# A change to a kernel

A Trainium2 kernel in raw Bass. Each change is traced through the code before it is run; then its result is given, and at the end why.

## The inputs

From the reference program:

~~~python
kernel_name = 'mk_gnn_preln_d4_gnn_r32_9c6296'
~~~

The reference program's inputs, by name, type and shape:

~~~text
x: float32 [3125, 128]
src: int32 [50000]
dst: int32 [50000]
edge_attr_16: float32 [50000, 16]
edge_attr_4: float32 [50000, 4]
edge_attr_8: float32 [50000, 8]
node_type_4: int32 [3125]
L1_gnn_W1: float32 [160, 128]
L1_gnn_b1: float32 [128]
L1_gnn_W2: float32 [128, 128]
L1_gnn_b2: float32 [128]
L2_gnn_W_l: float32 [128, 128]
L2_gnn_b_l: float32 [128]
L2_gnn_W_r: float32 [128, 128]
L2_gnn_b_r: float32 [128]
L2_gnn_att: float32 [4, 32]
L2_gnn_bias: float32 [128]
L3_gnn_W_up_s: float32 [32, 32]
L3_gnn_W_up_v: float32 [32, 32]
L3_gnn_W_r1: float32 [8, 8]
L3_gnn_W_r2: float32 [8, 128]
L3_gnn_W_dn_s: float32 [64, 64]
L3_gnn_W_dn_v: float32 [64, 32]
L3_gnn_W_sk_s: float32 [4, 32, 64]
L3_gnn_W_sk_v: float32 [4, 32, 32]
~~~

## The kernel

This version passes the check below. Parts that the changes do not touch are left out, as marked.

~~~python
from contextlib import ExitStack
import concourse.bass as bass
from concourse import mybir
F32 = mybir.dt.float32
BF16 = mybir.dt.bfloat16
I32 = mybir.dt.int32
F32R = mybir.dt.float32r
ALU = mybir.AluOpType
ACT = mybir.ActivationFunctionType
AX = mybir.AxisListType.X
P = 128
NODES, D = 3125, 128
EDGES = 50000
NBLK = -(-NODES // P)
NPAD = NBLK * P
NT = -(-EDGES // P)
NV = NT + NBLK - 1
VB = 5
NB = NV // VB
DEPTH = 3
SB = 4
NS = -(-NV // SB)
# ... lines 23 to 26 left out
VG = -(-NV // P)
VW = VG * P
HEADS, C = 4, 32
N_ATTR = 16 + 4 + 8
LAYERS = 3
SPECIES = 4
CH = 6
ROWS = 18 + 4 + 8
SH, RAD = 18, 22
# ... lines 36 to 42 left out
OUTW = 160
# ... lines 44 to 46 left out
SUBS = NPAD // SUBW
# ... lines 48 to 53 left out
NVA = NT + SUBS - 1
AV = 7
AB = -(-NVA // AV)
GA = -(-(NVA + 1) // P)
KEYS = NBLK * SUBW
BANKS = 8
ROOM_BIT = 3 * AV
HOTS = 20
RING = 3
ABLK = NBLK * P
HW = D + 2
SA = 17
GRP = 7
NSRC = 448
LA = GRP * SA
LW = LA
# ... lines 70 to 76 stand in the diff
assert GRP * NSRC >= NODES and all((s * 73 + 36) >> 11 == s * SUBW // NSRC for s in range(SUBS))
assert NB * VB == NV and (NB - PEEL) % DEPTH == 0 and AV <= BANKS - 1 and AB * AV < GA * P and SLOTS % 2 == 0 and NVA == NT + SUBS - 1 and SPAN * P <= 4096 and SUBS % PER_BLK == 0 and OBLK == 2 and OVER < P
def gnn_program(nc, x, edge_ids, last_dst, edge_attrs, species, w1a, w1b, b1, w2, row_params, wlr, wup,
                wr1, wr2, wdn_a, wdn_b, wsk, out):
    ctx = ExitStack()
    with ctx:
        def sb(name, shape, dt=F32):
            return ctx.enter_context(nc.sbuf_tensor(name, shape, dt))
        def sem(name):
            return ctx.enter_context(nc.semaphore(name))
        def dram(name, shape, dt=F32):
            return nc.dram_tensor(name, shape, dt).ap()
        group_table = dram("group_table", [4 * P, NSRC])
# ... lines 90 to 96 stand in the diff
        block_of_visit = dram("block_of_visit", [VG, P], I32)
        X = sb("X", [P, NBLK, D])
        SIZES = {}
        def place(name, shape, dt=F32):
            SIZES[name] = (sum(SIZES[n][1] for n in SIZES), -(-(shape[1] * shape[2] * shape[3] if len(shape) == 4 else shape[1] * shape[2] if len(shape) == 3 else shape[1]) // 8) * 8)
            return sb(name, shape, dt)
        ALL_W = 44208
        with nc.sbuf_tensor("ALL_R", [P, ALL_W], F32R) as ALL_R:
            pass
        HB = place("HB", [P, NBLK * HW])
        H = HB[:, 0:NBLK * D].rearrange("p (b d) -> p b d", b=NBLK)
        HT_AT = NV * 8 + NPAD + 136
        RX = place("RX", [P, HT_AT + 2 * NV * HEADS + 80])
        HT = (RX, HT_AT)
        with nc.sbuf_tensor("HOT_R", [P, 2 * VB * NSRC], F32R) as HOT_R:
            pass
        SCR = place("SCR", [P, 7688])
        AT = place("AT", [P, ROWS, NV + 1])
        EI = place("EI", [P, 5, VW])
# ... lines 116 to 118 left out
        G = place("G", [P, DEPTH, VB, D])
# ... lines 120 to 124 left out
        sum_words = low_sums[0:1, 0, 0:NS].bitcast(I32)
        node_of_row = sb("node_of_row", [P, OBLK, NBLK])
        jumps = sb("jumps", [P, OVER])
        src_idx = sb("src_idx", [P, NV + 1], I32)
# ... lines 129 to 159 left out
        PS = ctx.enter_context(nc.psum_tensor("PS", [P, 8, 512], F32))
        PSF = PS[:, :, :].rearrange("p a b -> p (a b)")
        def view(t, offset, dims, parts=P, dt=None):
            t, at = t if isinstance(t, tuple) else (t, 0)
            width = 1
            for n in t.shape[1:]:
                width *= n
            return bass.AP(t, offset + at, [[width, parts]] + [list(d) for d in dims])
        def adj(slot):
            return lambda c, m: exact((RX, slot * ABLK + c * m), [[1, m]])
# ... lines 170 to 174 left out
        PART1_AT = SH * (NV + 1)
        IN_AT = (ROWS * (NV + 1) - PART1_AT) // D - NBLK
        assert HIGH0_AT + NPAD <= 7680 and (NBLK - IN_AT) * D + OBLK * 2 * HW <= 4 * NT + 600
# ... lines 178 to 185 left out
        def sel_tile(m):
            return EI, m % SEL_RING * P
        def exact(at, dims, parts=P):
            tensor, offset = at
            name = [n for n, u in (("HB", HB), ("RX", RX), ("SCR", SCR), ("AT", AT), ("EI", EI), ("G", G), ("begins", begins)) if u is tensor][0]
            return bass.AP(ALL_R, SIZES[name][0] + offset, [[ALL_W, parts]] + [list(d) for d in dims])
# ... lines 192 to 206 left out
        assert 2 * NT + 602 + AB * BANK_W <= 4 * NT + 600 and (HOTS - 16) * KEYS // 2 <= 2 * NT + 602 and BANK_W % 4 == 0
        WIDE = (RING * PER_BLK + OVER) * SUBW
        KEY_AT = 22 * (NV + 1)
        assert NBLK * WIDE <= SIZES["RX"][1] + NPAD + 1280 and ROWS * (NV + 1) - KEY_AT >= 16 * KEYS // 2
        assert all((m * 171 >> 12) == m // (RING * PER_BLK) for m in range(SUBS))
        def wide(at, n):
            return exact((RX, 0), [[WIDE, NBLK], [1, 64 * SUBW]])[:, :, bass.ds(at, n)]
        IDS_AT = NPAD + 340
        def built_ids(g):
            return view(RX, IDS_AT + g * 3 * P, [[1, 3 * P]]).bitcast(I32)
        def key_rows(g):
            return view(G, g * 2 * P, [[1, 2 * P]])
# ... lines 219 to 221 left out
        def src_hot(v):
            return view(G, v % HOTS * P // 2, [[1, P // 2]]).bitcast(BF16)
# ... lines 224 to 227 left out
        for i in range(LAYERS):
            nodes = list(range(NBLK)) if i % 2 else list(range(NBLK - 1, -1, -1))
            for b in list(range(NBLK, SBLK)) + nodes:
# ... lines 231 to 239 left out
                slot = holds.index(b)
                used[slot] = n
                STEPS.append((i, b, slot, fetch, last))
# ... lines 243 to 247 left out
        assert sum(BATCH_OF, []) == list(range(NB))
# ... lines 249 to 252 left out
        HTF = view(HT, 0, [[1, NPAD]])
        MS_AT = NV * HEADS
        hid = view(RX, 0, [[1, NPAD]])
# ... lines 256 to 258 left out
        SUMS = (SCR, NPAD)
        assert 2 * NSRC + LA <= 1280
# ... lines 261 to 275 left out
        def fill_copy(f):
            g, j = FILLS[f]
            n = 1 if j == 1 else 4
            if j < 2:
                w = P
                dst = view(EI, 4 * j * VW + g * P, [[VW, n], [1, w]])
            else:
                w = min(P, NV + 1 - g * P)
                row = (0, 4, 8, 12, SH)[j - 2]
                dst = view(AT, row * (NV + 1) + g * P, [[NV + 1, n], [1, w]])
            return dst, view(PS, fill_bank(f) * 512, [[P, n], [1, w]])
        FETCH_RING = 3
        hot_fetches = lambda i: len(range(i, NB, FETCH_RING)) if i < FETCH_RING else 0
        SPARE_AT = RING * ABLK
        assert SPARE_AT + NSRC <= SIZES["RX"][1]
        def hot_fetched(k):
            return exact((RX, SPARE_AT), [[1, NSRC]]) if k % FETCH_RING == 2 else hot_src(k % FETCH_RING, 3)
        def hot_src(p, q):
            return HOT_R[:, (p * VB + q) * NSRC:(p * VB + q + 1) * NSRC]
        OHD_AT = 0
        PARTS3_AT = OHD_AT + 2 * VB * P // 2
        HIGH_AT = PARTS3_AT + 2 * VB * 24
        LOW_AT = HIGH_AT + VB * SA
        LEFT_AT = LOW_AT + VB * SA
        GROUP_AT = LEFT_AT + VB * 16
        GROUPED_AT = GROUP_AT + VB * GRP
        assert GROUPED_AT <= DEPTH * VB * (D + P) - 4 * VB * LA
        def grouped(p, j):
            return GROUPED_R[:, (2 * p + j) * VB * LA:(2 * p + j + 1) * VB * LA]
        def OHD(p):
            return view(G, OHD_AT + p * VB * P // 2, [[1, VB * P // 2]]).bitcast(BF16).rearrange("p (v n) -> p v n", v=VB)
        def attr_parts(p):
# ... lines 308 to 326 stand in the diff
        DIF_AT, ARG_AT, FACTOR_AT = KEEP_AT + 8, KEEP_AT + 12, KEEP_AT + 16
        CARRY_AT = 7200
        assert FACTOR_AT + HEADS <= CARRY_AT and CARRY_AT + 2 * P <= SH * (NV + 1)
        PRE_AT, SUF_AT, SIDE_AT, STATIC_AT = 512, 1024, 1536, 1792
        ROW_W = NV + 1
        assert STATIC_AT + 3 * ROW_W <= NBLK * HW
        SCAN_AT = RADIAL_AT + RG * P
        assert SCAN_AT + 4 * ROW_W <= 7688
        DENS, Z_PS = NPAD, 7 * 512
        assert DENS + 8 * NBLK <= Z_PS
        STARTS = [g * P + p0 for g, p0, _ in GROUPS]
        SIZE = [min(SB, NV - SB * j) for j in range(NS)]
        GROUP_OF = [max(i for i in range(len(GROUPS)) if STARTS[i] <= SB * j) for j in range(NS)]
        FIRST_SUM = [GROUP_OF.index(i) for i in range(len(GROUPS))]
        RATED = [-(-(g * P + p1) // SB) for g, p0, p1 in GROUPS]
        assert all(v % SB == 0 for v in STARTS)
        SUM_STEPS = []
        for j, i in enumerate(GROUP_OF):
            k = RATED[i] + 6
            if j:
                here = SUM_STEPS[-1]
                full = SUM_STEPS.count(here) >= (3 if here >= NS else 2 if here % 4 == 3 else 1)
                k = max(k, here + (1 if full or GROUP_OF[j - 1] != i else 0))
            SUM_STEPS.append(k)
        N_STEPS = SUM_STEPS[-1] + 2
        assert all(SUM_STEPS[FIRST_SUM[i]] < RATED[i + 1] + 5 for i in range(len(GROUPS) - 1))
        sums_at = lambda k: [j for j in range(NS) if SUM_STEPS[j] == k]
        group_at = lambda k, d: [i for i in range(len(GROUPS)) if RATED[i] + 1 + d == k]
        def rows_of(t, first, n, offset, dims):
            t, at = t if isinstance(t, tuple) else (t, 0)
            width = 1
# ... lines 358 to 371 stand in the diff
        carry = lambda i, at, n: view(AT, CARRY_AT + i * P + at, [[1, n]], 4)
        M_AT = 0
        C_AT = DEPTH * VB * MSG
        T_AT = C_AT + VB * C
        U_AT = T_AT + 3 * VB * C
        CH_AT = U_AT + VB * C
        W_AT = CH_AT + DEPTH * P
        AC_AT = NBLK * OUTW
        SKIP_AT = SPECIES_AT + NPAD
        HM_AT = SKIP_AT + SPECIES * OUTW
        assert HM_AT + 2 * SPECIES * 2 * P <= SH * (NV + 1)
        SKIP_STEP = 3
        assert SKIP_STEP * (NBLK + 1) < NB - DEPTH
        KEPT = 20
        def skip_sum(b):
            return view(AT, (SH + 4) * (NV + 1) + b * OUTW, [[1, OUTW]]) if b < KEPT else view(HB, (b - KEPT) * OUTW, [[1, OUTW]])
        assert KEPT * OUTW <= (ROWS - SH - 4) * (NV + 1)
# ... lines 389 to 391 left out
        def s(name):
            if name not in S:
                S[name] = sem(name)
            return S[name]
# ... lines 396 to 406 left out
        def load_all(eng):
# ... lines 408 to 410 left out
            eng.dma_start(rows_s[:], row_params.partition_broadcast(P)).then_inc(s("weights_loaded"), 16)
# ... lines 412 to 417 left out
        def _(sp):
# ... lines 419 to 425 left out
            sp.dma_start(rowi[:, 2 * NT:2 * NT + VW], block_of_visit.rearrange("g v -> (g v)").rearrange("(o n) -> o n", o=1)).then_inc(s("blocks_in"), 16)
# ... lines 427 to 432 left out
            for g in range(VG):
                sp.dma_start(dst_in_block[g * P * P:(g + 1) * P * P].rearrange("(p n) -> p n", p=P),
# ... lines 435 to 438 left out
            sp.dma_start(vector_rows, view(AT, (SH + 1) * (NV + 1), [[1, 3 * (NV + 1)]])).then_inc(s("vectors_moved"), 16)
            sp.wait_ge(s("stores_planned"), 1)
            for b in range(SBLK):
                copied = sp.value_load(store_words[0:1, b:b + 1], min_val=PER_BLK // 2, max_val=SLOTS // 2) if b < NBLK else SLOTS // 2
                sp.wait_ge(s("pair_copied"), copied)
                at = b % RING * P if b < NBLK else (RING + b - NBLK) * P
                m = ROWS_OF[b]
                sp.dma_start(adjacency[b][:, 0:NBLK * m].rearrange("p (c n) -> p c n", c=NBLK), wide(at, m).bitcast(F32)).then_inc(s(f"block_moved{b % RING}"), 16)
            for r in range(RING):
                sp.wait_ge(s(f"block_moved{r}"), 16 * stored(r))
            sp.wait_ge(s("vectors_moved"), 16)
            for n, (i, b, slot, fetch, last) in enumerate(STEPS):
                if n == 2 * SBLK + RING + 1:
                    sp.wait_ge(s("block_updated"), 2 * NBLK)
                    sp.dma_start(view(AT, (SH + 1) * (NV + 1), [[1, 3 * (NV + 1)]]), vector_rows).then_inc(s("vectors_moved"), 16)
                if fetch:
                    sp.wait_ge(s("block_summed"), last + 1)
# ... lines 456 to 467 stand in the diff
            for i in range(2):
                src = XL
                for c in range(CHUNKS):
                    sp.wait_ge(s("table_ready"), CHUNKS * i + c + 1)
                    sp.dma_start(tables[i][c * CB * P:(c + 1) * CB * P, :].rearrange("(b p) d -> p b d", p=P),
# ... lines 473 to 506 stand in the diff
                            sp.wait_ge(s("conv_weights_made"), k - DEPTH + 1)
                        sp.dma_start(bc(SCR, CH_AT + p * P, [[1, P]], 8 * VB),
                                     radial_hidden[bass.ds(k * 8 * VB, 8 * VB), :]).then_inc(s(f"hidden_back{p}"), 16)
                    batches(sp, load_hidden)
            for piece_no, (b0, b1) in enumerate(END_PARTS):
                b1 = min(b1, NBLK - 1)
                sp.wait_ge(s("result_ready"), piece_no + 1)
                sp.dma_start(out[b0 * P:b1 * P, :].rearrange("(b p) d -> p b d", p=P), X[:, b0:b1, :]).then_inc(s("out_written"), 16)
            sp.dma_start(out[(NBLK - 1) * P:NODES, :], X[0:NODES - (NBLK - 1) * P, NBLK - 1, :]).then_inc(s("out_written"), 16)
            sp.wait_ge(s("out_written"), 16 * (len(END_PARTS) + 1))
            sp.wait_ge(s("table_written"), written(2))
        @block.gpsimd
        def _(pool):
            pool.memset(X[:, NBLK - 1, :], 0.0).then_inc(s("constants_made"), 1)
            pool.iota(iota_i[:], pattern=[[1, P]], base=0, channel_multiplier=0).then_inc(s("constants_made"), 1)
# ... lines 522 to 534 left out
            for g in range(GA):
                at = bass.IndirectOffsetOnAxis(ap=stvi[:, g:g + 1], axis=0)
                pool.indirect_dma_start(built_ids(g), None, edge_ids, at).then_inc(s("built_ids_in"), 16)
            pool.wait_ge(s("tiles_found"), 1)
            for g in range(VG):
                at = bass.IndirectOffsetOnAxis(ap=tvi[:, g:g + 1], axis=0)
                pool.indirect_dma_start(id_rows(g), None, edge_ids, at).then_inc(s("ids_in"), 16)
            for g in range(VG):
                at = bass.IndirectOffsetOnAxis(ap=tvi[:, g:g + 1], axis=0)
# ... lines 544 to 546 left out
                pool.indirect_dma_start(view(SCR, (g % 2) * N_ATTR * P, [[1, N_ATTR * P]]), None, edge_attrs, at).then_inc(s(f"attrs_in{g % 2}"), 16)
            pool.memset(wr1_s[:], 0.0).then_inc(s("radial_zeroed"), 1)
            pool.wait_ge(s("idx_made"), 1)
            for i in range(2):
                pool.wait_ge(s(f"radial_rows_stored{i}"), 32)
            for c in range(4):
                pool.tensor_scalar(view(SCR, HIGH0_AT + c * NSRC, [[1, NSRC]]), iota_h[:, 0:NSRC], bv[:, c:c + 1], None, ALU.is_equal).then_inc(s("groups_made"), 1)
            pool.wait_ge(s("groups_made"), 4)
            pool.dma_start(group_table.rearrange("(c p) n -> p c n", p=P), view(SCR, HIGH0_AT, [[NSRC, 4], [1, NSRC]])).then_inc(s("groups_stored"), 16)
            pool.wait_ge(s("groups_stored"), 16)
            for r in range(RING):
                pool.wait_ge(s(f"block_moved{r}"), 16 * stored(r))
            pool.wait_ge(s("block_summed"), FIRST)
            for k in range(NB):
                if k >= FETCH_RING:
                    pool.wait_ge(s("attrs_summed"), k - FETCH_RING + 1)
                at = view(EI, 2 * VW + VB * k + 3, [[1, 1]]).bitcast(I32)
# ... lines 564 to 577 stand in the diff
                pool.wait_ge(s("table_written"), written(i + 1))
                def gather(k, p, m):
                    if late(k, DEPTH):
                        pool.wait_ge(s("messages_ready"), k - DEPTH + 1)
                    for q in range(VB):
                        pool.indirect_dma_start(G[:, p, q, :], None, tables[i],
                                                bass.IndirectOffsetOnAxis(ap=src_idx[:, VB * k + q:VB * k + q + 1], axis=0)
                                                ).then_inc(s(f"{name}_gathered{p}"), 16)
                batches(pool, gather)
        @block.scalar
        def _(act):
            load_all(act)
            def deviation(n):
                act.wait_ge(s("var_ready"), n + 1)
                act.activation(small[:, 4, :], small[:, 3, :], ACT.Sqrt).then_inc(s("std_ready"), 1)
            def norm_part(n):
# ... lines 594 to 628 left out
            def dst_hot(k):
# ... lines 630 to 633 left out
                for q in range(VB):
                    ins = act.activation(OHD(p)[:, q], iota[:], ACT.Abs, bias=view(EI, 3 * VW + VB * k + q, [[1, 1]]), scale=-1.0)
                ins = act.activation(hot_src(p, VB - 1), iota_h[:, 0:NSRC], ACT.Abs, bias=view(EI, 2 * VW + VB * k + VB - 1, [[1, 1]]), scale=-1.0)
# ... lines 637 to 696 left out
            def sum_one_hot(j):
                v, n = SB * j, SIZE[j]
                if j >= DEPTH:
                    act.wait_ge(s("sum_done"), j - DEPTH + 1)
                hot = OHS(j)
                for q in range(n):
                    ins = act.activation(hot[:, q], iota[:], ACT.Abs, bias=view(EI, 3 * VW + v + q, [[1, 1]]), scale=-1.0)
# ... lines 704 to 707 left out
                if j >= 2:
                    act.wait_ge(s("sum_done"), j - 1)
# ... lines 710 to 714 left out
            for k in range(N_STEPS):
                if 1 <= k <= RG // 2:
                    act.wait_ge(s("hidden_pre_made"), k)
                    act.activation(view(SCR, RADIAL_AT + (k - 1) * 256, [[1, 256]]), PS[:, 5, 0:256], ACT.Silu,
# ... lines 719 to 723 left out
                for j in sums_at(k):
# ... lines 725 to 744 left out
            def weights_and_hot(k, p):
# ... lines 746 to 749 left out
                for q in range(VB):
                    ins = act.activation(OH[:, p, q, :], iota[:], ACT.Abs, bias=view(EI, 3 * VW + VB * k + q, [[1, 1]]), scale=-1.0)
                ins.then_inc(s("conv_distance"), 1)
                b = k // SKIP_STEP - 1
                if k % SKIP_STEP == 1 and 0 <= b < NBLK:
                    act.wait_ge(s("skip_made"), b + 1)
                    act.activation(skip_sum(b), PS[:, 7, 0:OUTW], ACT.Copy, scale=0.5 * 32.0 ** -0.5).then_inc(s("skip_copied"), 1)
# ... lines 757 to 761 left out
            def gate_part(piece_no):
                b0, b1 = END_PARTS[piece_no]
                gates = view(SCR, b0 * OUTW, [[OUTW, b1 - b0], [1, 64]])
# ... lines 765 to 776 left out
        def _(dve):
# ... lines 778 to 902 left out
            keys_of = lambda i: view(G, i * P, [[2 * P, GA], [1, P]])
# ... lines 904 to 950 left out
            dve.tensor_copy(view(EI, 2 * VW + 3, [[VB, NB]]).bitcast(I32), view(EI, 2 * VW + 3, [[VB, NB]]))
            dve.tensor_copy(src_idx[:], EI[:, 0, 0:NV + 1]).then_inc(s("idx_made"), 1)
            dve.wait_ge(s("constants_made"), 8)
            def one_hot(dst, kind, k):
                return dve.tensor_tensor(dst, view(iota, 0, [[0, VB], [1, P]]), view(EI, kind * VW + VB * k, [[1, VB], [0, P]]), ALU.is_equal)
# ... lines 956 to 991 left out
            def attr_batch(k):
# ... lines 993 to 996 left out
                member = view(G, GROUP_AT, [[GRP, VB], [1, GRP], [0, SA]])
                part16 = lambda j: attr_parts(p)[:, :, j * 16:(j + 1) * 16]
                left = view(G, LEFT_AT, [[16, VB], [1, 16]])
                half = lambda at: view(G, at, [[SA, VB], [1, SA]])
                by_group = lambda at: view(G, at, [[SA, VB], [0, GRP], [1, SA]])
                into = lambda j: grouped(p, j).rearrange("p (v g a) -> p v g a", v=VB, g=GRP)
                def src_hot_of(q):
                    return dve.tensor_scalar(hot_src(p, q), iota_h[:, 0:NSRC], view(EI, 2 * VW + VB * k + q, [[1, 1]]), None, ALU.is_equal)
                dve.tensor_tensor(view(G, GROUP_AT, [[GRP, VB], [1, GRP]]), view(iota, 0, [[0, VB], [1, GRP]]),
                                  view(EI, VW + VB * k, [[1, VB], [0, GRP]]), ALU.is_equal)
# ... lines 1007 to 1133 left out
            done(dve.tensor_tensor(H[:], H[:], view(rows_s, D, [[0, NBLK], [1, D]]), ALU.mult))
            done(dve.tensor_reduce(self_score[:], H[:].rearrange("p b (h c) -> p b h c", h=HEADS), AX, ALU.add))
            def hot_by_dst(k):
                w = SIZE[k] * P
                dve.wait_ge(s(f"near_in{k % DEPTH}"), 16 * (k // DEPTH + 1))
                if k >= DEPTH:
                    dve.wait_ge(s("z_made"), k - DEPTH + 1)
                dve.tensor_scalar(view(OH, k % DEPTH * VB * P, [[1, w]]), near(k % DEPTH)[:, 0:w], tv[:, 0, 0:1], None, ALU.is_equal).then_inc(s("z_hot"), 1)
            def begin(g):
                if g == 0:
                    done(dve.memset(begins[:, 0:VG * HEADS * P + 1], -BIG))
                inner = view(begins, g * HEADS * P + 1, [[P, HEADS], [1, P - 1]])
                done(dve.tensor_tensor(inner, view(dst_rows, (3 * g + 1) * P + 1, [[0, HEADS], [1, P - 1]]),
                                       view(dst_rows, (3 * g + 1) * P, [[0, HEADS], [1, P - 1]]), ALU.not_equal))
                done(dve.tensor_scalar(inner, inner, -BIG, None, ALU.mult))
            leaky = []
# ... lines 1150 to 1161 stand in the diff
                    rows = z(k - 1, [[D, n1], [1, D]])
                    weighted = mark(dve.tensor_tensor(rows, rows, view(rows_s, D, [[0, n1], [1, D]]), ALU.mult))
                for d, piece in enumerate((scan_visits, carry_over, take_carries, below_maxima, place_maxima)):
                    for i in group_at(k, d):
                        piece(i)
                if k < NS:
                    dve.wait_ge(s("z_read"), k + 1)
                    rows = z(k, [[1, n * D]])
                    leaky.append(mark(dve.scalar_tensor_tensor(rows, rows, 0.2, rows, ALU.mult, ALU.max)))
                if 1 <= k <= NS:
                    dve.wait_ge(s("dve_step"), weighted)
                    dve.tensor_reduce(view(HT, SB * HEADS * (k - 1), [[1, n1 * HEADS]]), z(k - 1, [[C, n1 * HEADS], [1, C]]), AX, ALU.add).then_inc(s("scored"), 1)
            def list_ends():
                for g in range(VG):
                    dve.tensor_copy(view(HB, SIDE_AT + g * 4, [[1, 4]]), view(dst_rows, g * 3 * P + P, [[0, 4]]))
                    ins = dve.tensor_copy(view(HB, SIDE_AT + (VG + g) * 4, [[1, 4]]), view(dst_rows, g * 3 * P + 2 * P - 1, [[0, 4]]))
# ... lines 1178 to 1202 left out
            def pack_words():
                dve.wait_ge(s("blocks_in"), 32)
                at = SPECIES_AT + NPAD + SPECIES * OUTW
                word = sum_words[0:1, 0:NS]
                shifted = view(AT, at + VW, [[1, NS]], 1).bitcast(I32)
                block = lambda q: view(AT, at + q, [[SB, NS]], 1).bitcast(I32)
                done(dve.tensor_copy(word, block(0)))
                for q in range(1, SB):
# ... lines 1211 to 1213 left out
            def scan_visits(i):
# ... lines 1215 to 1219 left out
                dve.tensor_tensor(masked, rows_of(PS, p0, n, Z_PS, [[P, HEADS], [1, P]]),
# ... lines 1221 to 1246 left out
            def take_carries(i):
# ... lines 1248 to 1250 left out
                dve.tensor_copy(rows_of(HT, p0, n, END_AT + 8, [[1, 8]]), rows_of(PS, p0, n, Z_PS, [[1, 8]])).then_inc(s("turned_read"), 1)
# ... lines 1252 to 1259 left out
            def below_maxima(i):
# ... lines 1261 to 1263 left out
                dve.tensor_copy(view(HT, MS_AT + v0 * HEADS, [[1, HEADS], [HEADS, n]]), view(PS, Z_PS + p0, [[P, HEADS], [1, n]])).then_inc(s("turned_read"), 1)
# ... lines 1265 to 1269 left out
            def place_maxima(i):
                g, p0, p1 = GROUPS[i]
                n, v0 = p1 - p0, STARTS[i]
                if i:
                    dif, arg = view(AT, DIF_AT, [[1, HEADS]]), view(AT, ARG_AT, [[1, HEADS]])
                    dve.wait_ge(s("shift_made"), i)
                    done(dve.tensor_copy(dif, view(PS, Z_PS + 8, [[1, HEADS]])))
                    dve.tensor_tensor(dif, view(PS, Z_PS + 12, [[1, HEADS]]), dif, ALU.subtract).then_inc(s("turned_read"), 1)
                    dve.wait_ge(s("turned_read"), 5 * i + 5)
                    dve.tensor_scalar(arg, dif, view(AT, KEEP_AT + i, [[1, 1]]), None, ALU.mult).then_inc(s("maxima_placed"), 1)
                else:
                    dve.sem_inc(s("turned_read"))
                m = view(HT, MS_AT + v0 * HEADS, [[HEADS, n], [1, HEADS]])
                dve.tensor_tensor(m, m, view(EI, 4 * VW + v0, [[1, n], [0, HEADS]]), ALU.mult).then_inc(s("maxima_placed"), 1)
            def rescale(i):
                v = STARTS[i] - 1
                word = dve.value_load(sum_words[0:1, v // SB:v // SB + 1])
                block = (word >> (5 * (v % SB))) & 31
                at = dve.snap(block * D, min_val=0, max_val=(NBLK - 1) * D)
                dens = dve.snap(block * 8 + DENS, min_val=DENS, max_val=DENS + (NBLK - 1) * 8)
                dve.wait_ge(s("factor_ready"), i)
                dve.wait_ge(s("sum_done"), FIRST_SUM[i])
                acc = PSF[:, bass.ds(at, D)].rearrange("p (h c) -> p h c", h=HEADS)
                dve.tensor_tensor(acc, acc, view(AT, FACTOR_AT, [[1, HEADS], [0, C]]), ALU.mult)
                both = PSF[:, bass.ds(dens, 8)]
                dve.tensor_tensor(both[:, 0:HEADS], both[:, 0:HEADS], view(AT, FACTOR_AT, [[1, HEADS]]), ALU.mult)
# ... lines 1296 to 1304 stand in the diff
            list_ends()
            for k in range(DEPTH):
                hot_by_dst(k)
            join_ends()
            dve.memset(PS[:, 0:5, :], 0.0)
            dve.memset(PS[:, 6, :], 0.0)
            for k in range(N_STEPS):
                rate(k)
                if k + DEPTH < NS:
                    hot_by_dst(k + DEPTH)
                if k < VG:
                    begin(k)
                if k == RG // 2 + 1:
                    dve.wait_ge(s("radial_hidden_ready"), RG // 2)
                    dve.memset(PS[:, 5, :], 0.0).then_inc(s("sums_zeroed"), 1)
                for j in sums_at(k):
# ... lines 1321 to 1326 left out
            dve.wait_ge(s("sum_done"), NS)
# ... lines 1328 to 1338 left out
            for half, (b0, b1) in enumerate(HALVES):
                n = b1 - b0
                heads = lambda t: t[:, b0:b1, :].rearrange("p b (h c) -> p b h c", h=HEADS)
                factor = lambda t: view(t, b0 * HEADS, [[HEADS, n], [1, HEADS], [0, C]])
# ... lines 1343 to 1345 left out
                done(dve.tensor_tensor(heads(XR), view(PS, b0 * D, [[D, n], [C, HEADS], [1, C]]), factor(node_max), ALU.mult))
# ... lines 1347 to 1364 left out
            def by_species(g):
                w = min(2, NBLK - 2 * g) * P
                for kind in range(SPECIES):
                    ins = dve.scalar_tensor_tensor(view(AT, HM_AT + (g % 2 * SPECIES + kind) * 2 * P, [[1, w]]),
                                                   view(AT, SPECIES_AT + g * 2 * P, [[1, w]]), float(kind),
# ... lines 1370 to 1376 left out
            def where_to_add(k):
                word = dve.value_load(block_words[0:1, bass.ds(k, 1)])
# ... lines 1379 to 1389 left out
            def message(k, p, m):
# ... lines 1391 to 1393 left out
                y = lambda dims: view(AT, (SH + 1) * (NV + 1) + VB * k, dims)
# ... lines 1395 to 1401 left out
                dve.tensor_tensor(view(SCR, T_AT, [[96, VB], [C, 3], [1, C]]), view(G, g0 + C, [[D, VB], [C, 3], [1, C]]),
                                  y([[1, VB], [NV + 1, 3], [0, C]]), ALU.mult)
                dve.tensor_tensor(view(SCR, C_AT, [[C, VB], [1, C]]), view(G, g0, [[D, VB], [1, C]]), view(SCR, w0 + 64, [[P, VB], [1, C]]), ALU.mult).then_inc(s("conv_parts"), 1)
                dve.tensor_tensor(view(SCR, m0, [[MSG, VB], [1, C]]), view(G, g0, [[D, VB], [1, C]]), view(SCR, w0, [[P, VB], [1, C]]), ALU.mult)
                add_up(k, 0, at, adds)
                dve.wait_ge(s("conv_parts"), k + 1)
                dve.tensor_tensor(view(SCR, m0 + 96, [[MSG, VB], [64, 3], [1, C]]), view(SCR, C_AT, [[C, VB], [0, 3], [1, C]]),
                                  y([[1, VB], [NV + 1, 3], [0, C]]), ALU.mult)
                add_up(k, 1, at, adds)
                dve.tensor_reduce(view(SCR, U_AT, [[C, VB], [1, C]]), view(SCR, T_AT, [[96, VB], [1, C], [C, 3]]), AX, ALU.add).then_inc(s("conv_dot"), 1)
                add_up(k, 2, at, adds)
                dve.tensor_tensor(view(SCR, m0 + 64, [[MSG, VB], [64, 3], [1, C]]), view(G, g0 + C, [[D, VB], [C, 3], [1, C]]),
                                  view(SCR, w0 + C, [[P, VB], [0, 3], [1, C]]), ALU.mult)
                add_up(k, 3, at, adds)
                dve.wait_ge(s("conv_dot"), k + 1)
                dve.scalar_tensor_tensor(view(SCR, m0 + C, [[MSG, VB], [1, C]]), view(SCR, U_AT, [[C, VB], [1, C]]), INV_SQRT3,
                                         view(SCR, w0 + 96, [[P, VB], [1, C]]), ALU.mult, ALU.mult).then_inc(s("messages_ready"), 1)
# ... lines 1419 to 1430 left out
            for b in range(NBLK):
                dve.wait_ge(s("update_made"), b + 1)
                dve.scalar_tensor_tensor(view(SCR, b * OUTW, [[1, OUTW]]), PS[:, 4 + b % 4, 0:OUTW], 0.5 * 32.0 ** -0.5, skip_sum(b), ALU.mult, ALU.add).then_inc(s("update_copied"), 1)
# ... lines 1434 to 1436 left out
                for piece_no, (b0, b1) in enumerate(END_PARTS):
                    if b != min(b1 + 2, NBLK - 1):
                        continue
                    at = lambda c, dims: view(SCR, b0 * OUTW + c, [[OUTW, b1 - b0]] + dims)
# ... lines 1441 to 1448 left out
        def _(pe):
# ... lines 1450 to 1508 left out
            for k in range(AB):
                _, words = nc.values_load_multi_w_load_instructions(bank_words[0:1, k * BANK_W:(k + 1) * BANK_W], engines=[mybir.EngineType.PE], min_val=0, max_val=(BANKS - 1) * 512,
                                                                    skip_runtime_bounds_check_because="a masked and shifted bank number, or the count of a slot")
                pe.wait_ge(s("banks_zeroed"), words[AV] & 255)
                for q in range(min(AV, NVA - AV * k)):
                    v = AV * k + q
                    pe.wait_ge(s("visit_hot"), v + 1)
                    pe.matmul(PSF[:, bass.ds(words[q], KEYS)], src_hot(v), key_hot(v), start=False, stop=False,
                              skip_group_check=True).then_inc(s("visit_built"), 1)
            def attr_sums(k):
# ... lines 1519 to 1522 left out
                pe.wait_ge(s(f"rows_gathered{k % FETCH_RING}"), 16 * (k // FETCH_RING + 1))
                for q in range(VB):
                    for j in range(PARTS_L):
                        pe.matmul(PS[0:LA, 2, 0:NSRC], grouped(p, j)[:, q * LA:(q + 1) * LA], hot_fetched(k) if q == 3 else hot_src(p, q),
                                  start=False, stop=False, skip_group_check=True)
                for q in range(VB):
                    b = (word >> (5 * q)) & 31
                    ins = pe.matmul(PSF[:, bass.ds(b * DSLOT + 4 * 512, 48)], OHD(p)[:, q], attr_parts(p)[:, q],
                                    start=False, stop=False, skip_group_check=True)
# ... lines 1532 to 1548 left out
            for n, (i, b, slot, fetch, last) in enumerate(STEPS):
                if fetch:
                    pe.wait_ge(s(f"block_moved{slot}"), 16 * (stored(slot) + fetch))
# ... lines 1552 to 1557 left out
                for j, c in enumerate(order):
                    if i and n % SBLK == 0 and j in (0, NBLK - 2):
                        pe.wait_ge(s("block_updated"), NBLK * i - (2 if j == 0 else 0))
                    ins = pe.matmul(PS[0:m, n % 2, 0:2 * w], (adj(slot) if slot is not None else first_adj(b))(c, m), both(i % 2, c, w), start=j == 0, stop=j == NBLK - 1 and not node)
# ... lines 1562 to 1616 left out
            def spread_ends():
# ... lines 1618 to 1621 left out
                for i in range(2):
                    ins = pe.matmul(PS[:, 2 + i, 0:NV], ones_row[:], view(EI, (3 + i) * VW, [[1, NV]], 1), start=True, stop=True)
                ins.then_inc(s("ends_spread2"), 1)
            def turned(k):
                word = pe.value_load(sum_words[0:1, k:k + 1])
                pe.wait_ge(s("z_hot"), k + 1)
                if k >= 1:
                    pe.wait_ge(s("z_read"), k)
# ... lines 1630 to 1632 left out
                for q in range(SIZE[k]):
                    b = (word >> (5 * q)) & 31
                    ins = pe.matmul(view(PS, Z_PS + q * P, [[1, P]]), view(OH, (k % DEPTH * VB + q) * P, [[1, P]]),
                                    view(RX, b * D, [[1, D]]), start=True, stop=True)
                ins.then_inc(s("z_made"), 1)
                if k < RG // 2:
                    if k == 0:
                        pe.wait_ge(s("radial_loaded"), 16 * (1 + VPG))
                    else:
                        pe.wait_ge(s("radial_hidden_ready"), k)
                    pe.matmul(PS[:, 5, 0:256], wr1_s[:], view(SCR, RADIAL_AT + k * 256, [[1, 256]]), start=True, stop=True).then_inc(s("hidden_pre_made"), 1)
            def weighted_sums(j):
                i, v, n = GROUP_OF[j], SB * j, SIZE[j]
                if j == 0:
                    pe.wait_ge(s("sums_zeroed"), 2)
                word = pe.value_load(sum_words[0:1, j:j + 1])
                if j == FIRST_SUM[i]:
                    pe.wait_ge(s("maxima_placed"), 2 * i + 1)
                    if i:
                        pe.wait_ge(s("rescaled"), i)
                pe.wait_ge(s("sum_hot"), j + 1)
# ... lines 1654 to 1660 stand in the diff
            def turn_scores(i, k):
                g, p0, p1 = GROUPS[i]
                n = min(P, NV - g * P)
                pe.wait_ge(s("scored"), RATED[i])
                pe.wait_ge(s("z_read"), min(k + 1, NS))
                for h in range(HEADS):
                    ins = pe.transpose(view(PS, Z_PS + h * P, [[1, P]], n), view(HT, g * P * HEADS + h, [[HEADS, n]]), ident[:])
                ins.then_inc(s("turned_out"), 1)
            def turn_ends(i, k):
                pe.wait_ge(s("to_turn"), 3 * i + 1)
                pe.wait_ge(s("z_read"), min(k + 1, NS))
                for j in range(2):
                    ins = pe.transpose(PS[0:4, 7, j * P:(j + 1) * P], view(HT, END_AT + 4 * j, [[1, 4]]), ident[:])
                ins.then_inc(s("turned_out"), 1)
            def turn_carries(i, k):
                pe.wait_ge(s("to_turn"), 3 * i + 2)
                pe.wait_ge(s("z_read"), min(k + 1, NS))
                for j in range(2):
                    ins = pe.transpose(view(PS, Z_PS + 4 * j, [[1, 4]]), carry(j, 0, P), ident[0:4, 0:4])
                ins.then_inc(s("turned_out"), 1)
            def turn_maxima(i, k):
# ... lines 1682 to 1684 left out
                pe.wait_ge(s("z_read"), min(k + 1, NS))
                for h in range(HEADS):
                    ins = pe.transpose(view(PS, Z_PS + h * P, [[1, n]]), view(HB, PRE_AT + h * P, [[1, P]], n), ident[0:n, 0:n])
                ins.then_inc(s("turned_out"), 1)
            def spread_shift(i, k):
# ... lines 1690 to 1692 left out
                pe.wait_ge(s("z_read"), min(k + 1, NS))
                pe.matmul(view(PS, Z_PS + 8, [[1, HEADS]]), view(AT, LAST_AT, [[1, P]]), view(AT, LASTM_AT + (i - 1) * HEADS, [[1, HEADS]]), start=True, stop=True)
                pe.matmul(view(PS, Z_PS + 12, [[1, HEADS]]), ones_row[:], view(HT, MS_AT + STARTS[i] * HEADS, [[1, HEADS]], 1),
# ... lines 1696 to 1701 left out
            for k in range(N_STEPS + 1):
# ... lines 1703 to 1705 left out
                if k + 1 < NS:
                    turned(k + 1)
                for j in sums_at(k - 1):
# ... lines 1709 to 1731 left out
            def skip(b):
# ... lines 1733 to 1735 left out
                for kind in range(SPECIES):
                    ins = pe.matmul(PS[:, 7, 0:OUTW], view(AT, HM_AT + (b // 2 % 2 * SPECIES + kind) * 2 * P + b % 2 * P, [[1, P]]),
                                    view(AT, SKIP_AT + kind * OUTW, [[1, OUTW]]), start=kind == 0, stop=kind == SPECIES - 1)
# ... lines 1739 to 1750 left out
            def update(b):
# ... lines 1752 to 1756 left out
                pe.matmul(ps[:, 0:96], sums_t(0), wdna_s[:], start=True, stop=False, skip_group_check=True)
                ins = pe.matmul(ps[:, 96:160], sums_t(1), wdnb_s[:], start=True, stop=True, skip_group_check=True)
# ... lines 1759 to 1770 left out
def kernel(x, src, dst, edge_attr_16, edge_attr_4, edge_attr_8, node_type_4, L1_gnn_W1, L1_gnn_b1, L1_gnn_W2, L1_gnn_b2,
# ... lines 1772 to 1778 left out
    ids = np.full((3, NT * P), NPAD - 1, i32)
# ... lines 1780 to 1783 left out
    types = np.zeros((NPAD,), i32)
# ... lines 1785 to 1789 left out
    skip = np.zeros((D, SPECIES, OUTW), f32)
# ... lines 1791 to 1801 left out
    arrays = {
# ... lines 1803 to 1806 left out
        "species": types,
# ... lines 1808 to 1811 left out
        "wsk": skip.reshape(D, SPECIES * OUTW),
# ... lines 1813 to 1819 left out
~~~

## The check

Each version is built for the chip and then run in the instruction-level simulator with its race detector on. The run must end, and the outputs must be finite and agree with the reference within bounds. A version can fail by a data race, a semaphore race, a deadlock, NaN or inf, wrong values, a read of memory that it has not written, or a refusal by the build. The simulator fills memory that was never written with NaN and refuses most reads of bytes that still belong to an earlier tile.

## Change 1, to the kernel above

~~~diff
--- before.py
+++ after.py
@@ -70,7 +70,7 @@
 PARTS_L = 2
 VPG = P // 8
 RG = -(-NV // VPG)
-ROWS_RING = 5
+ROWS_RING = 27
 GROUPS = ((0, 0, 64), (0, 64, 128), (1, 0, 64), (1, 64, 128), (2, 0, 64), (2, 64, 96), (2, 96, 128), (3, 0, NV - 3 * P))
 DSLOT = 64
 assert CB * CHUNKS == NBLK
@@ -90,7 +90,6 @@
         tables = [dram(f"table{i}", [NPAD, D]) for i in range(2)]
         adjacency = dram("adjacency", [SBLK, P, ABLK])
         vector_rows = dram("vector_rows", [P, 3 * (NV + 1)])
-        gathered_rows = dram("gathered_rows", [P, NV * D])
         radial_rows = dram("radial_rows", [VG * P, 8 * P])
         radial_hidden = dram("radial_hidden", [VPG * RG * 8, P])
         dst_in_block = dram("dst_in_block", [VG * P * P], mybir.dt.int16)
@@ -308,19 +307,36 @@
             return view(G, PARTS3_AT + p * VB * 24, [[1, VB * 24]]).bitcast(BF16).rearrange("p (v n) -> p v n", v=VB)
         Z_AT = 0
         ROWS_AT = 2 * VB * D
-        RADIAL_AT = ROWS_AT + (ROWS_RING - DEPTH) * VB * D
+        RADIAL_AT = ROWS_AT + 2 * VB * D
         NEAR_AT = 5888
         assert RADIAL_AT + RG * P <= 7680 and NEAR_AT + DEPTH * VB * P // 2 <= SH * (NV + 1)
-        def score_rows(i):
-            return view(G, i * VB * D, [[D, SB], [1, D]]) if i < DEPTH else view(SCR, ROWS_AT + (i - DEPTH) * VB * D, [[D, SB], [1, D]])
+        SPECIES_AT = 0
+        RB_AT = (SH + 4) * (NV + 1)
+        OHS_AT = SPECIES_AT + NPAD + SPECIES * OUTW
+        BATCH_W = SB * D
+        ROW_SLOTS = [(G, i * VB * D) for i in range(DEPTH)]
+        ROW_SLOTS += [(SCR, ROWS_AT + i * BATCH_W) for i in range(2)]
+        ROW_SLOTS += [(AT, RB_AT + i * BATCH_W) for i in range(6)]
+        ROW_SLOTS += [(EI, i * BATCH_W) for i in range(3 * VW // BATCH_W)]
+        ROW_SLOTS += [(AT, OHS_AT + DEPTH * BATCH_W)]
+        ROW_SLOTS += [(AT, SPECIES_AT + i * BATCH_W) for i in range(NPAD // BATCH_W)]
+        IN_RADIAL = len(ROW_SLOTS)
+        ROW_SLOTS += [(SCR, RADIAL_AT + i * BATCH_W) for i in range(RG * P // BATCH_W)]
+        assert len(ROW_SLOTS) == ROWS_RING and RB_AT + 6 * BATCH_W <= ROWS * (NV + 1)
+        assert OHS_AT + (DEPTH + 1) * BATCH_W <= NEAR_AT
+        GATHER_SEMS = 5
+        def gathered(j):
+            return f"rows_gathered{j % GATHER_SEMS}"
+        def gathered_count(j):
+            return 16 * hot_fetches(j % GATHER_SEMS) + 16 * SB * (j // GATHER_SEMS) + 16 * SIZE[j]
+        def rows_at(j):
+            return ROW_SLOTS[j % ROWS_RING]
+        def score_rows(j):
+            return view(*rows_at(j), [[D, SB], [1, D]])
         def near(i):
             return view(AT, NEAR_AT + i * VB * P // 2, [[1, SB * P // 2]]).bitcast(mybir.dt.int16)
         radial = view(SCR, RADIAL_AT, [[P, RG], [1, P]])
         END_AT = 2 * NV * HEADS
-        SPECIES_AT = 0
-        RB_AT = (SH + 4) * (NV + 1)
-        BACK = 6
-        assert RB_AT + BACK * SB * D <= ROWS * (NV + 1)
         LAST_AT = 6848
         LASTM_AT = LAST_AT + P
         KEEP_AT = LASTM_AT + HEADS * len(GROUPS)
@@ -358,14 +374,12 @@
             for m in t.shape[1:]:
                 width *= m
             return bass.AP(t, first * width + offset + at, [[width, n]] + [list(d) for d in dims])
-        def back_rows(j):
-            return AT, RB_AT + j % BACK * SB * D
         PAD = 96
         assert 2 * SB * PAD <= NBLK * 32 and DENS + 8 * (NBLK - 1) + PAD <= Z_PS
         def padded(j):
             return means, j % 2 * SB * PAD
         def OHS(j):
-            return view(AT, SPECIES_AT + NPAD + SPECIES * OUTW + j % DEPTH * SB * P, [[P, SB], [1, P]])
+            return view(AT, OHS_AT + j % DEPTH * SB * P, [[P, SB], [1, P]])
         self_exp = view(SCR, 0, [[1, 2 * HEADS * NBLK]])
         static = lambda i, at, n, step=1: view(HB, STATIC_AT + i * ROW_W + at, [[step, n]], 4)
         scan = lambda i, at, n, step=1: view(SCR, SCAN_AT + i * ROW_W + at, [[step, n]], 4)
@@ -456,12 +470,6 @@
                     m = NBLK * ROWS_OF[b]
                     sp.dma_start(exact((RX, slot * ABLK), [[1, m]]).bitcast(F32), adjacency[b][:, 0:m]).then_inc(s(f"block_moved{slot}"), 16)
             SP_HIDDEN = RG // 2 + DEPTH + 2
-            def load_rows(j):
-                v, w = SB * j, SIZE[j] * D
-                sp.wait_ge(s(f"rows_stored{j % ROWS_RING}"), 16 * (j // ROWS_RING + 1))
-                if j >= BACK:
-                    sp.wait_ge(s("sum_done"), j - BACK + 1)
-                sp.dma_start(view(*back_rows(j), [[1, w]]), gathered_rows[:, v * D:v * D + w]).then_inc(s(f"rows_back{j % BACK}"), 16)
             sp.wait_ge(s("attrs_summed"), NB)
             sp.dma_start(view(AT, SPECIES_AT + NPAD + SPECIES * OUTW, [[1, VW]], 1).bitcast(I32),
                          block_of_visit.rearrange("g v -> (g v)").rearrange("(o n) -> o n", o=1)).then_inc(s("blocks_in"), 16)
@@ -473,34 +481,22 @@
                                  src[:, c * CB:(c + 1) * CB]).then_inc(s("table_written"), 16)
                 if i == 0:
                     sp.wait_ge(s("attrs_summed"), NB)
-                    sp.dma_start(view(AT, SPECIES_AT, [[1, NPAD]]).bitcast(I32), species.partition_broadcast(P)).then_inc(s("species_loaded"), 16)
                     sp.dma_start(view(AT, SKIP_AT, [[1, SPECIES * OUTW]]), wsk).then_inc(s("species_loaded"), 16)
                     sp.dma_start(radial, radial_rows.rearrange("v (a e) -> (v a) e", e=P)[0:RG * P, :].rearrange("(g p) e -> p g e", p=P)).then_inc(s("radial_loaded"), 16)
                     sp.wait_ge(s("radial_zeroed"), 1)
                     for j in range(VPG):
                         sp.dma_start(wr1_s[8 * j:8 * j + 8, 8 * j:8 * j + 8], wr1.rearrange("(a q) c -> a q c", q=VB)[:, 0, 0:8]).then_inc(s("radial_loaded"), 16)
-                    for k in range(NS + DEPTH):
-                        if k < NS:
-                            if k >= DEPTH:
-                                sp.wait_ge(s("z_hot"), k - DEPTH + 1)
-                            w = SIZE[k] * P
-                            sp.dma_start(near(k % DEPTH)[:, 0:w], dst_in_block[k * SB * P:k * SB * P + w].partition_broadcast(P)).then_inc(s(f"near_in{k % DEPTH}"), 16)
+                    for k in range(NS):
                         if k >= DEPTH:
-                            n = k - DEPTH
-                            slot, w = n % ROWS_RING, SIZE[n] * D
-                            sp.wait_ge(s(f"rows_gathered{slot}"), 16 * hot_fetches(slot) + 16 * SB * (n // ROWS_RING) + 16 * SIZE[n])
-                            sp.dma_start(gathered_rows[:, n * SB * D:n * SB * D + w], score_rows(slot).rearrange("p a b -> p (a b)")[:, 0:w]).then_inc(s(f"rows_stored{slot}"), 16)
-                            for j in sums_at(n + 2):
-                                load_rows(j)
+                            sp.wait_ge(s("z_hot"), k - DEPTH + 1)
+                        w = SIZE[k] * P
+                        sp.dma_start(near(k % DEPTH)[:, 0:w], dst_in_block[k * SB * P:k * SB * P + w].partition_broadcast(P)).then_inc(s(f"near_in{k % DEPTH}"), 16)
                         if k == SP_HIDDEN:
                             sp.wait_ge(s("radial_hidden_ready"), RG // 2)
                             sp.dma_start(radial_hidden.rearrange("(g p) e -> p g e", p=P), radial).then_inc(s("hidden_stored"), 16)
-                    for k in range(NS + 2, N_STEPS):
-                        for j in sums_at(k):
-                            load_rows(j)
-                    for i in range(ROWS_RING):
-                        sp.wait_ge(s(f"rows_stored{i}"), 16 * len(range(i, NS, ROWS_RING)))
                     sp.wait_ge(s("hidden_stored"), 16)
+                    sp.wait_ge(s("sum_done"), NS)
+                    sp.dma_start(view(AT, SPECIES_AT, [[1, NPAD]]).bitcast(I32), species.partition_broadcast(P)).then_inc(s("species_loaded"), 16)
                 if i == 1:
                     def load_hidden(k, p, m):
                         if late(k, DEPTH):
@@ -564,14 +560,14 @@
                 pool.indirect_dma_start(hot_fetched(k).bitcast(F32), None, group_table, bass.IndirectOffsetOnAxis(ap=at, axis=0)).then_inc(s(f"rows_gathered{k % FETCH_RING}"), 16)
             pool.wait_ge(s("table_written"), written(1))
             for k in range(NS):
-                i, m = k % ROWS_RING, k // ROWS_RING
+                if k == IN_RADIAL:
+                    pool.wait_ge(s("hidden_stored"), 16)
                 if k >= ROWS_RING:
-                    pool.wait_ge(s("z_read"), k - ROWS_RING + 1)
-                    pool.wait_ge(s(f"rows_stored{i}"), 16 * m)
+                    pool.wait_ge(s("sum_done"), k - ROWS_RING + 1)
                 for q in range(SIZE[k]):
                     v = SB * k + q
-                    pool.indirect_dma_start(score_rows(i)[:, q], None, tables[0],
-                                            bass.IndirectOffsetOnAxis(ap=src_idx[:, v:v + 1], axis=0)).then_inc(s(f"rows_gathered{i}"), 16)
+                    pool.indirect_dma_start(score_rows(k)[:, q], None, tables[0],
+                                            bass.IndirectOffsetOnAxis(ap=src_idx[:, v:v + 1], axis=0)).then_inc(s(gathered(k)), 16)
             pool.wait_ge(s("species_loaded"), 32)
             pool.tensor_copy(view(AT, SPECIES_AT, [[1, NPAD]]), view(AT, SPECIES_AT, [[1, NPAD]]).bitcast(I32)).then_inc(s("species_ready"), 1)
             for i, name in ((1, "conv"),):
@@ -1150,12 +1146,12 @@
             def rate(k):
                 z = lambda j, dims: view(SCR, Z_AT + j % 2 * VB * D, dims)
                 if k < NS:
-                    i, n = k % ROWS_RING, SIZE[k]
-                    dve.wait_ge(s(f"rows_gathered{i}"), 16 * hot_fetches(i) + 16 * SB * (k // ROWS_RING) + 16 * n)
+                    n = SIZE[k]
+                    dve.wait_ge(s(gathered(k)), gathered_count(k))
                     dve.wait_ge(s("z_made"), k + 1)
                     if k >= 2:
                         dve.wait_ge(s("scored"), k - 1)
-                    dve.tensor_tensor(z(k, [[D, n], [1, D]]), view(PS, Z_PS, [[D, n], [1, D]]), score_rows(i)[:, 0:n], ALU.add).then_inc(s("z_read"), 1)
+                    dve.tensor_tensor(z(k, [[D, n], [1, D]]), view(PS, Z_PS, [[D, n], [1, D]]), score_rows(k)[:, 0:n], ALU.add).then_inc(s("z_read"), 1)
                 if 1 <= k <= NS:
                     n1 = SIZE[k - 1]
                     dve.wait_ge(s("dve_step"), leaky[k - 1])
@@ -1296,9 +1292,8 @@
                 dve.tensor_tensor(both[:, HEADS:8], both[:, HEADS:8], view(AT, ARG_AT, [[1, HEADS]]), ALU.subtract).then_inc(s("rescaled"), 1)
             def weigh(j):
                 i, v, n = GROUP_OF[j], SB * j, SIZE[j]
-                dve.wait_ge(s(f"rows_back{j % BACK}"), 16 * (j // BACK + 1))
                 dve.wait_ge(s("probs_ready"), i + 1)
-                rows = view(*back_rows(j), [[D, n], [C, HEADS], [1, C]])
+                rows = view(*rows_at(j), [[D, n], [C, HEADS], [1, C]])
                 dve.tensor_tensor(rows, rows, view(HT, v * HEADS, [[HEADS, n], [1, HEADS], [0, C]]), ALU.mult).then_inc(s("weighed"), 1)
             done(dve.memset(view(means, 0, [[1, 2 * SB * PAD]]), 0.0))
             pack_words()
@@ -1654,7 +1649,7 @@
                 pe.wait_ge(s("weighed"), j + 1)
                 for q in range(n):
                     b = (word >> (5 * q)) & 31
-                    pe.matmul(PSF[:, bass.ds(b * P, P)], OHS(j)[:, q], view(AT, back_rows(j)[1] + q * D, [[1, D]]), start=False, stop=False, skip_group_check=True)
+                    pe.matmul(PSF[:, bass.ds(b * P, P)], OHS(j)[:, q], view(rows_at(j)[0], rows_at(j)[1] + q * D, [[1, D]]), start=False, stop=False, skip_group_check=True)
                     ins = pe.matmul(PSF[:, bass.ds(b * 8 + DENS, PAD)], OHS(j)[:, q], view(padded(j)[0], padded(j)[1] + q * PAD, [[1, PAD]]),
                                     start=False, stop=False, skip_group_check=True)
                 ins.then_inc(s("sum_done"), 1)
~~~

### Trace

**Step 1. The diff, hunk by hunk.**
- `ROWS_RING` goes from 5 to 27.
- The DRAM tensor `gathered_rows` goes.
- `ROW_SLOTS` is new: G, SCR, AT, EI, AT, AT, SCR. `GATHER_SEMS = 5`, `gathered`, `gathered_count`, `rows_at` and `IN_RADIAL` are new; `BACK` goes.
- `back_rows` goes; `OHS` uses `OHS_AT`.
- SP loses `load_rows`, the stores and their waits. The species load moves behind `sum_done` at NS.
- The Pool gather waits on `hidden_stored` at k = `IN_RADIAL`, and on `sum_done` from k = 27.
- `rate` waits on `gathered(k)`; `weigh` loses its `rows_back` wait; the PE matmul reads `rows_at(j)`.

**Step 2. Layout.** NBLK = 25, NPAD = 3200, NV = 415, NB = 83, NS = 104, VW = 512, RG = 26, BATCH_W = 512.
- Slots 0..2: G at 0, 640, 1280, inside 1920 columns.
- Slots 3, 4: SCR 1280..2304. RADIAL_AT = 1280 + 1280 = 2560, the old value.
- Slots 5..10: AT 9152..12224, under 12480.
- Slots 11..13: EI 0..1536, its rows 0 to 2.
- Slot 14: OHS_AT = 3840, so AT 5376..5888, ending exactly at `NEAR_AT`.
- Slots 15..20: AT 0..3072, below `SKIP_AT` = 3200.
- Slots 21..26: SCR 2560..5632, since 3328 // 512 = 6; SCAN_AT is 5888.

The total is 27 and `IN_RADIAL` is 21. The printed asserts hold and no two slots overlap.

**Step 3. Are the new places still in use when filled?** Does anything need EI rows 0 to 2? `src_idx` was copied from row 0 before `idx_made`. Rows 1 and 2 feed the attribute batches and the Pool's hot fetch. SP waits `sp.wait_ge(s("attrs_summed"), NB)` before it writes table 0, and Pool waits `table_written` before the first gather, so those batches are over. Later printed readers use `3 * VW` and `4 * VW`. AT rows below 18 were attribute rows, closed by the same chain. `vector_rows` return to AT 7904..9152, just below slot 5. Who else might use the AT area at 9152 in left-out lines is not printed.

**Step 4. Radial area.** Gather 21 writes SCR 2560 on. Its guard is `if k == IN_RADIAL: pool.wait_ge(s("hidden_stored"), 16)`. That store waits `radial_hidden_ready` at 13, which covers 13 * 256 = 3328 columns, and its completion ends the read. Can it hang? SP reaches it at k = 18 after `z_hot` 16, given by `hot_by_dst(15)` at DVE step 12. That needs gathers only through 12, and 21 are issued freely. The guard is safe.

**Step 5. Reuse and deadlock.** Gather 27 waits `sum_done` 1. RATED[0] = 16, so SUM_STEPS[0] = 22, and PE sums it in iteration 23 after `turned(24)`. That needs rows through 23, less than 27. Later groups start with lag at most 22: j = 16 has step 38, and j = 80 has 88 + 6 = 94. Within a group the steps advance by at most one per batch. Gather 103 waits `sum_done` 77, well before step 103. No cycle appears.

For overwriting, `sum_done` follows the PE read of batch k - 27, which follows `weighed`, which follows DVE's read in `rate`. Reuse is ordered.

**Step 6. Which increment meets the wait of `rate`?** Pool issues:
`.then_inc(s(gathered(k)), 16)` with `f"rows_gathered{j % GATHER_SEMS}"`.
The old gather k waited `z_read` k - 4 and `rows_stored` of its slot from k = 5. With five slots and five semaphores, one batch was outstanding per semaphore.

Now the first trips are these. k = 0 issues 4 DMAs on `rows_gathered0`, k = 1 on 1, up to k = 4 on 4. k = 5 again issues 4 DMAs on `rows_gathered0`, with no wait: `IN_RADIAL` is 21 and `ROWS_RING` is 27. k = 10, 15 and 20 follow likewise. Up to 5 batches, 20 DMAs, can be in flight on that one semaphore.

DVE at k = 0 waits `16 * hot_fetches(0) + 0 + 64`. hot_fetches(0) = len(range(0, 83, 3)) = 28, so the target is 448 + 64 = 512. The four DMAs of batch 0 bring 64, and so do those of batch 5. 512 can be reached with, say, 60 from batch 0 and 4 from batch 5.

Does anything force batch 0 to finish before batch 5 is issued? No: Pool meets no wait between them. Does Pool's queue order completion? The Trainium skill's DMA page says nothing orders DMAs across the 16 engines, and that two in-flight DMAs on one semaphore can meet an earlier one's wait while part of its data is still missing. It asks for one semaphore per in-flight slot. Here 27 slots share 5.

**Step 7. Middle and last trips.** At k = 50 Pool waits `sum_done` 24, while `rate` may be near step 46. Batches 45 and 50 can both be outstanding on `rows_gathered0`. The wait for 45, at 448 + 64 * 9 + 64 = 1088, can be met by increments of 50. At k = 103, `rows_gathered3` has hot_fetches = 0 and target 64 * 20 + 48 = 1328; it is the last batch there, so the total is exact. The counts are arithmetically right, yet not attributable where, as at 0 and 45, a later batch of the same semaphore can be outstanding too.

**Step 8. Consequence on data.** `dve.tensor_tensor(z(k...), ..., score_rows(k)[:, 0:n], ALU.add)` may then read a slot whose gather has not landed. `weigh` has no wait of its own on the gather any more and rests on the same count. The unordered memory access is a consequence of the ambiguous wait.

**Step 9. Remaining places.** The species load runs after `sum_done` NS, so the slots at AT 0..3072 are free. `species_loaded` still totals 32 before Pool's copy. Conv gathers into G wait `table_written` written(2), which SP issues after that same `sum_done` wait. The PE operand is F32 SBUF in every slot, like the former AT view. Whether a left-out line still waits on `rows_stored` or `rows_back` is not visible.

**Step 10. Weighing.** Layout, reuse and progress hold on the printed lines. The fault is the sharing of `rows_gathered0`..`4` by gathers of which several are in flight. It is met at the first `rate` waits, ahead of any bad value. A detector that took Pool's queue as completing in order would let it through, and that is the remaining chance of a pass. The forecast is a semaphore race on `rows_gathered0`, with a data race on the gathered rows as the second possibility.

Verdict before the run: it fails with a semaphore race (chance of passing: 24 in 100).

### Result

The version failed with a semaphore race.

~~~text
SemaphoreRace: DVE (I-17462) waits for semaphore $148 rows_gathered0 >= 512, which can be met by Pool (I-1344) (incremented it to 464), Pool (I-1347) (incremented it to 480), Pool (I-1350) (incremented it to 496), Pool (I-1353) (incremented it to 512) and also by Pool (I-1344) (incremented it to 464), Pool (I-1347) (incremented it to 480), Pool (I-1350) (incremented it to 496), Pool (I-1353) (incremented it to 512), Pool (I-1470) (incremented it to 624): on hardware the wait may pass after either.
~~~

## Trying a fix

Step 6 found it: the wait for 512 is `rate` at k = 0. Pool I-1344 to I-1353 are batch 0 (464 to 512); I-1470, reaching 624, is the third gather of batch 10. Each batch must finish before its semaphore's next batch is issued.

~~~diff
--- before.py
+++ after.py
@@ -565,4 +565,6 @@
                 if k >= ROWS_RING:
                     pool.wait_ge(s("sum_done"), k - ROWS_RING + 1)
+                if k >= GATHER_SEMS:
+                    pool.wait_ge(s(gathered(k)), gathered_count(k - GATHER_SEMS))
                 for q in range(SIZE[k]):
                     v = SB * k + q
~~~

Batch k now starts only after the full count of batch k - 5 on its semaphore, 512 for batch 0, so later increments follow all that `rate` counted. The 27 slots stay, no semaphore is added, and the new wait needs only gathers already issued, so it cannot close a cycle. The remaining risk is a second fault: a left-out reader of the AT or EI columns that now hold rows. Chance of passing: 77 in 100.

The patched version passed the check.

The run confirms that holding batch k until batch k - 5 has reached its full count removes the semaphore race, and no fault behind it showed; the patched version was not run on a chip. The patch cures the fault: batches on one name now follow one another, and 27 slots and 5 semaphores stay. It gives up more than five batches in flight at once, and Pool's queue stands still while an older batch lands.

## Why change 1 failed

The rule is the one on the Trainium skill's DMA page: transfers in flight together on one semaphore can jointly satisfy a wait meant for the earlier one. Before the change `pool.wait_ge(s("z_read"), k - ROWS_RING + 1)` kept it, because with as many semaphores as slots, `rate` had passed its wait first.

A chip could give wrong values too: the page reports stale data measured from such sharing.

The trace in hindsight. Step 6 decided it.

Step 5 is false in one number: "j = 80 has 88 + 6 = 94". Batches 64 to 79 run from step 86 to 98, so `max(k, here + 1)` gives 99. The lag is 19, still within 22, so no cycle follows.

The patched version's pass supports the trace on slot layout, reuse and progress in the simulator. It does not isolate the stale read of step 8, which no run showed. What steps 3 and 9 left open, the users of AT at 9152 and any leftover `rows_stored` or `rows_back` wait, made no run fail.

To carry over. When a change lets more DMAs be in flight on one completion semaphore, as a deeper ring with fewer semaphores than slots does, check for each wait that every transfer it does not count is issued either after all the transfers it counts have landed or after the wait has passed. Transfers that one wait counts together, like the gathers of one batch, may be in flight together; correct cumulative counts do not tell which transfer landed.
